# A change to a kernel

A Trainium2 kernel in raw Bass. Each change is traced through the code before it is run; then its result is given, and at the end why.

## The inputs

The reference program's inputs, by name, type and shape:

~~~text
x: float32 [64, 64, 256]
ctx_2048: float32 [64, 64, 256]
itok_BxS_0_1023: int32 [64, 64]
mask_BxS2_bk0: bool [64, 64]
L0_ffn_gate_w: float32 [32, 256]
L0_ffn_gate_bias: float32 [32]
L0_ffn_w1: float32 [32, 256, 128]
L0_ffn_w2: float32 [32, 128, 256]
L0_ffn_w3: float32 [32, 256, 128]
L0_ffn_shared_gate: float32 [256, 256]
L0_ffn_shared_up: float32 [256, 256]
L0_ffn_shared_down: float32 [256, 256]
L1_xattn_Wh: float32 [2, 128, 128]
L1_xattn_wg_w: float32 [256, 256]
L1_xattn_wo_w: float32 [256, 256]
L1_xattn_gn_gamma: float32 [256]
L1_xattn_gn_beta: float32 [256]
L1_ffn_in_gamma: float32 [256]
L1_ffn_in_beta: float32 [256]
L1_ffn_agg_w: float32 [256, 256]
L1_ffn_agg_b: float32 [256]
L1_ffn_pn_gamma: float32 [256]
L1_ffn_pn_beta: float32 [256]
L1_ffn_d1_w: float32 [256, 1024]
L1_ffn_d1_b: float32 [1024]
L1_ffn_d2_w: float32 [1024, 256]
L1_ffn_d2_b: float32 [256]
L1_ffn_bc_w: float32 [256, 256]
L1_ffn_bc_b: float32 [256]
L1_ffn_gate_w: float32 [256, 256]
L1_ffn_gate_b: float32 [256]
L1_ffn_out_gamma: float32 [256]
L1_ffn_out_beta: float32 [256]
L2_xattn_W_kvc: float32 [256, 64]
L2_xattn_W_dq: float32 [256, 96]
L2_xattn_W_uq: float32 [96, 2048]
L2_xattn_W_qr: float32 [96, 1024]
L2_xattn_W_uk: float32 [64, 2048]
L2_xattn_W_kr: float32 [64, 64]
L2_xattn_W_uv: float32 [64, 2048]
L2_xattn_W_o: float32 [2048, 256]
L2_ffn_w1: float32 [704, 256]
L2_ffn_w2: float32 [704, 256]
L2_ffn_w3: float32 [256, 704]
L3_xattn_gamma: float32 []
L3_ffn_gate_w: float32 [8, 256]
L3_ffn_w1: float32 [8, 256, 176]
L3_ffn_w2: float32 [8, 176, 256]
L3_ffn_w3: float32 [8, 256, 176]
L3_ffn_sw1: float32 [256, 176]
L3_ffn_sw2: float32 [176, 256]
L3_ffn_sw3: float32 [256, 176]
~~~

## The kernel

This version passes the check below. Parts that the changes do not touch are left out, as marked.

~~~python
from contextlib import ExitStack
import numpy as np
import concourse.bass as bass
from concourse import mybir
ALU = mybir.AluOpType
ACT = mybir.ActivationFunctionType
AX = mybir.AxisListType
F32 = mybir.dt.float32
BF16 = mybir.dt.bfloat16
I32 = mybir.dt.int32
U32 = mybir.dt.uint32
U8 = mybir.dt.uint8
P = 128
B, S, D = 64, 64, 256
N = B * S
NT = N // P
DK = D // P
LN_EPS = 1e-5
# ... lines 19 to 24 left out
EPS1, STEPS1, HID1 = 1e-6, 4, 1024
# ... lines 26 to 50 left out
class Chain:
    def __init__(self, eng, sem, start=0):
        self.eng, self.sem, self.start, self.n = eng, sem, start, 0
    def link(self, ins):
        self.n += 1
        ins.then_inc(self.sem, 1)
        self.eng.wait_ge(self.sem, self.start + self.n)
# ... lines 58 to 66 left out
    def put(name, v, rows=slice(0, P)):
# ... lines 68 to 95 left out
def open_sems(nc, ctx, names):
    OPENED.append(names)
    got = {n: nc.alloc_semaphore(f"{n}_{len(OPENED)}") for n in names.split()}
    HELD.extend(got.values())
    return got
# ... lines 101 to 114 left out
def newton_rstd(nc, c, link, src, mean, rstd, cols, eps):
# ... lines 116 to 118 left out
    mean, y = mean[:, cols], rstd[:, cols]
    row = lambda n: c.small[:, n, cols]
# ... lines 121 to 124 left out
    link(v.scalar_tensor_tensor(out=row(2), in0=row(0), scalar=0.25, in1=row(0), op0=ALU.mult, op1=ALU.mult))
    link(v.scalar_tensor_tensor(out=row(3), in0=row(1), scalar=1.0 / D, in1=row(2), op0=ALU.mult, op1=ALU.add))
    var, t = row(4), row(0)
    link(v.tensor_scalar(var, row(3), eps, None, ALU.add))
    link(v.tensor_scalar(t.bitcast(I32), var.bitcast(I32), 1, None, ALU.logical_shift_right))
    link(v.tensor_scalar(y.bitcast(I32), t.bitcast(I32), -1, RSQRT_SEED, ALU.mult, ALU.add))
    for _ in range(3):
# ... lines 132 to 151 stand in the diff
def transpose_tile(nc, c, bank, src):
    for k in range(DK):
        last = nc.tensor.transpose(bank[:, k * P:(k + 1) * P], src[:, k * P:(k + 1) * P], c.ident)
# ... lines 155 to 162 left out
def stage_l0_attention(nc, c):
    with ExitStack() as ctx:
        sb = lambda n, sh, dt=F32: ctx.enter_context(nc.sbuf_tensor(n, sh, dt))
        CTX, LEAD, KR, R, CH = 10, 3, 6, 3, 4
        PER = NT // CH
# ... lines 168 to 176 left out
        k_rest = sb("k_rest", [P, KR, D]); k_parts = sb("k_parts_a", [P, KR, 3, D], BF16)
# ... lines 178 to 184 stand in the diff
        block = ctx.enter_context(nc.Block())
# ... lines 186 to 248 left out
        def _(pool):
            def split(t):
# ... lines 251 to 254 left out
                nc.gpsimd.tensor_tensor(rest, src, upper(src), ALU.subtract).then_inc(s["a_split"], 1)
                pool.wait_ge(s["a_split"], t + 1)
                nc.gpsimd.tensor_copy(parts[:, 1, :], upper(rest))
                nc.gpsimd.tensor_tensor(parts[:, 2, :], rest, upper(rest), ALU.subtract).then_inc(s["k_low_ready"], 1)
            def turn(t):
                pool.wait_ge(s["rot_ready"], t + 1)
                wait(pool, "k_low_ready", t)
# ... lines 262 to 267 stand in the diff
            steps((0, split), (-1, turn))
        @block.tensor
        def _(pe):
            def features(t):
                pe.wait_ge(s["xn_ready"], t + 1)
                wait(pe, "feat_copied", t)
                transpose_tile(nc, c, feat, xn[:, t % R, :]).then_inc(s["feat_ready"], 1)
# ... lines 275 to 354 left out
        def _(dve):
# ... lines 356 to 362 left out
            def norm(t):
                if t == 0:
                    chunk_stats(0)
                    newton_rstd(nc, c, ch.link, c.bn, c.mean, c.rstd, slice(0, PER), LN_EPS)
                if t == PER:
                    for n in range(1, CH):
                        chunk_stats(n)
                    newton_rstd(nc, c, ch.link, c.bn, c.mean, c.rstd, slice(PER, NT), LN_EPS)
                wait(dve, "feat_ready", t + 1 - R)
                normalize(nc, c, xn[:, t % R, :], t).then_inc(s["xn_ready"], 1)
# ... lines 373 to 382 left out
            def soften(t):
                if t == 0:
                    dve.wait_ge(s["a_masks"], 32)
# ... lines 386 to 390 left out
# ... lines 391 to 397 stand in the diff
                dve.wait_ge(s["read_ready"], t + 1)
# ... lines 399 to 405 stand in the diff
                                           op0=ALU.mult, op1=ALU.add))
    ch.link(nc.vector.bn_stats(at_tile(c.bn, t), at_tile(c.x, t)))
    ch.eng.sem_inc(done, 1)
# ... lines 409 to 411 left out
def stage_l0_ffn(nc, c):
    with ExitStack() as ctx:
        sb = lambda n, sh, dt=F32: ctx.enter_context(nc.sbuf_tensor(n, sh, dt))
        NE, LATE, R, GROUP, HALF = NT * E0, NT // 2, 3, 4, NT // 2 * E0
# ... lines 416 to 435 left out
# ... lines 436 to 442 stand in the diff
# ... lines 443 to 452 left out
        def _(sp):
            for t in range(NT):
                sp.wait_ge(s["xn_ready"], t + 1)
                sp.dma_start(c.xn_rows[t * P:(t + 1) * P, 0:D], xn[:, t % R, :]).then_inc(s[xn_stored[t % R]], 16)
            sp.wait_ge(s["weighted"], 1)
            sp.dma_start(c.xn_rows[0:N, D:D + E0].rearrange("(t p) e -> p t e", p=P),
                         ta[:, :].rearrange("p (t e) -> p t e", e=E0)).then_inc(s["weights_stored"], 16)
            sp.wait_ge(s["ids_ready"], 1)
            sp.dma_start(c.slot_ids.rearrange("h p b -> p h b"), ids[:, :, :]).then_inc(s["ids_stored"], 16)
            sp.wait_ge(s["ids_stored"], 16)
            flat = c.slot_ids.rearrange("h p b -> (h p b)")
            sp.dma_start(c.idx[:, :], flat.rearrange("(g p) -> p g", p=P),
                         allow_slow_non_contiguous=True).then_inc(s["ids_back"], 16)
            sp.dma_start(c.slot_token[:, :], flat.rearrange("(e n) -> n e", n=CAP0),
                         allow_slow_non_contiguous=True).then_inc(s["ids_back"], 16)
            for n in range(R):
                sp.wait_ge(s[xn_stored[n]], 16 * len(range(n, NT, R)))
            sp.wait_ge(s["weights_stored"], 16)
            sp.wait_ge(s["ids_back"], 32)
        @block.gpsimd
        def _(pool):
            nc.gpsimd.memset(zeros_b[:, :], 0.0).then_inc(s["zero_set"], 1)
# ... lines 475 to 479 left out
                transpose_tile(nc, c, feat(t), xn[:, t % R, :]).then_inc(s["feat_ready"], 1)
# ... lines 481 to 597 left out
        def _(dve):
# ... lines 599 to 604 left out
            def norm(t):
                wait(dve, "feat_ready", t + 1 - R)
                wait(dve, xn_stored[t % R], 16 * (t // R))
                normalize(nc, c, xn[:, t % R, :], t).then_inc(s["xn_ready"], 1)
# ... lines 609 to 613 left out
                v.tensor_tensor(hT[:, t % 2, :], hid(t)[:, D:2 * D], sig[:, t % 2, :], ALU.mult).then_inc(s["hT_ready"], 1)
# ... lines 615 to 703 left out
            def number_slots():
# ... lines 705 to 708 left out
                row, tile = (found[:, :, :].rearrange("p (h v) b -> p h v b", v=2)[:, :, n, :] for n in range(2))
                blank = c.blank.unsqueeze(1).broadcast_to([P, 2, BB])
                v.tensor_scalar(taken[:, :, :], tile, 0.5, None, ALU.is_gt)
                ch.link(v.scalar_tensor_tensor(out=number[:, :, :], in0=tile, scalar=float(P), in1=row, op0=ALU.mult, op1=ALU.add))
                ch.link(v.scalar_tensor_tensor(out=number[:, :, :], in0=number[:, :, :], scalar=float(P), in1=blank,
                                               op0=ALU.subtract, op1=ALU.subtract))
                ch.link(v.tensor_tensor(number[:, :, :], number[:, :, :], taken[:, :, :], ALU.mult))
# ... lines 716 to 721 stand in the diff
                    product(t)
# ... lines 723 to 749 left out
def stage_l0_experts(nc, c):
    with ExitStack() as ctx:
        sb = lambda n, sh, dt=F32: ctx.enter_context(nc.sbuf_tensor(n, sh, dt))
        W, XG, XT, Y = 4, 6, 3, 4
# ... lines 754 to 761 left out
        block = ctx.enter_context(nc.Block())
# ... lines 763 to 771 left out
        def _(sp):
            for g in range(PAIRS0):
                wait(sp, "down_ready", g + 1 - W)
                sp.dma_start(w13[:, g % W, :, :, :].rearrange("p a k n -> p (a k n)"),
                             c.d["e0w13"][g]).then_inc(s[w_loaded[g % W]], 16)
                sp.dma_start(w2[:, g % W, :, :].rearrange("p a n -> p (a n)"),
                             c.d["e0w2"][g]).then_inc(s[w_loaded[g % W]], 16)
# ... lines 779 to 809 left out
                transpose_tile(nc, c, feat(g), xg[:, g % XG, 0:D]).then_inc(s["feat_ready"], 1)
# ... lines 811 to 824 left out
                nc.tensor.transpose(turned(g), hid[:, g % 2, :], c.ident).then_inc(s["turned_ready"], 1)
# ... lines 826 to 900 left out
        block = ctx.enter_context(nc.Block())
# ... lines 902 to 907 left out
        GR = NT // WIDE
# ... lines 909 to 912 left out
        def _(sp):
            def load(g):
                wait(sp, "m_summed", g + 1 - MR)
                for a, dst in enumerate((c.gate1[:, some(g), :], second[:, g % MR, :, :])):
                    sp.dma_start(dst, c.moe[a][0:N, :].rearrange("(n p) d -> p n d", p=P)[:, some(g), :]).then_inc(
                        s[f"m_loaded{g % MR}"], 16)
            load(0)
            sp.dma_start(wg[:, :, :], c.d["wg"].rearrange("(k p) n -> p k n", p=P)).then_inc(s["c_weights"], 16)
            load(1)
            for n, name in enumerate(("t1", "t2")):
                sp.dma_start(raw12[:, n, :].rearrange("p (k n) -> p k n", k=DK),
                             c.d[name].rearrange("(k p) n -> p k n", p=P)).then_inc(s["q_loaded"], 16)
            full = HID2 // P
            sp.dma_start(raw3[:, 0:full, :], c.d["t3"][0:full * P, :].rearrange("(k p) n -> p k n", p=P)).then_inc(s["q_loaded"], 16)
            sp.wait_ge(s["q_zero"], 1)
            sp.dma_start(raw3[0:HID2 - full * P, full, :], c.d["t3"][full * P:HID2, :]).then_inc(s["q_loaded"], 16)
            for g in range(2, GR):
                load(g)
            sp.wait_ge(s["q_loaded"], 64)
# ... lines 932 to 960 left out
                    transpose_tile(nc, c, feat(j), xn[:, j, :]).then_inc(s["feat_ready"], 1)
# ... lines 962 to 988 left out
        def _(act):
            for i in range(0, NT // WIDE):
                for j, t in token_loop(i, WIDE):
                    act.wait_ge(s["feat_ready"], ready(t, WIDE))
                    act.wait_ge(s["used_ready"], freed(t))
                    act.copy(xT[:, j, :, :].rearrange("p k n -> p (k n)"), feat(j)[:, 0:D]).then_inc(s["feat_copied"], 1)
                for j, t in token_loop(i, WIDE):
                    act.wait_ge(s["gate_ready"], ready(t, WIDE))
                    act.wait_ge(s["m_added"], t // WIDE + 1)
                    nc.scalar.activation(at_tile(c.gate1, t), gate(j)[:, 0:D], ACT.Relu).then_inc(s["gate_copied"], 1)
            act.wait_ge(s["mixT_ready"], 1)
            act.copy(c.mixT[:, :, :].rearrange("p h n -> p (h n)"), c.bank[0][:, 0:H1 * P])
# ... lines 1001 to 1059 left out
def stage_l1_mix(nc, c):
    with ExitStack() as ctx:
        sb = lambda n, sh, dt=F32: ctx.enter_context(nc.sbuf_tensor(n, sh, dt))
        PAIRS, RING = NT // 2, 3
        wo = sb("wo_m", [P, DK, D]); gamma = sb("gn_gamma", [P, DK]); beta = sb("gn_beta", [P, DK])
# ... lines 1065 to 1071 stand in the diff
        cols = lambda p: slice(2 * p, 2 * p + 2)
# ... lines 1073 to 1079 left out
        def _(sp):
            for dst, src in ((wo[:, :, :], c.d["wo"].rearrange("(k p) n -> p k n", p=P)),
                             (gamma[:, :], c.d["gng"]), (beta[:, :], c.d["gnb"])):
                sp.dma_start(dst, src).then_inc(s["m_weights"], 16)
        @block.gpsimd
        def _(pool):
            def power(p):
                pool.wait_ge(s["var_ready"], p + 1)
                nc.gpsimd.tensor_tensor(rs[:, cols(p)], ve[:, cols(p)], c.minus_half[:, 0:2],
                                        ALU.pow).then_inc(s["rstd_ready"], 1)
            def gated(p):
                pool.wait_ge(s["gained"], p + 1)
                flat = yT[:, p % RING, :, :, :].rearrange("p a k n -> p (a k n)")
                nc.gpsimd.tensor_tensor(flat, flat, c.gate1[:, cols(p), :].rearrange("p t n -> p (t n)"),
                                        ALU.mult).then_inc(s["yT_ready"], 1)
            for n in range(PAIRS + 2):
                if n < PAIRS:
                    power(n)
                if n >= 2:
                    gated(n - 2)
# ... lines 1100 to 1132 left out
        def _(act):
            def norm(p):
                act.wait_ge(s["shift_ready"], p + 1)
                wait(act, "turned_ready", p + 1 - RING)
                for a, t in enumerate(pair(p)):
                    last = nc.scalar.activation(y[:, p % RING, a, :], mixed(p)[:, a * D:(a + 1) * D], ACT.Identity,
                                                bias=shift[:, t:t + 1], scale=rs[:, t:t + 1])
                last.then_inc(s["normed"], 1)
            def gain(p):
# ... lines 1142 to 1147 left out
                last.then_inc(s["gained"], 1)
            act.wait_ge(s["m_weights"], 48)
            for n in range(1, PAIRS + 2):
                if n <= PAIRS:
                    norm(n - 1)
                if n >= 2:
# ... lines 1154 to 1160 stand in the diff
                for a, t in enumerate(pair(p)):
                    last = v.bn_stats(bn[:, t, :], mixed(p)[:, a * D:(a + 1) * D])
# ... lines 1163 to 1166 left out
                v.tensor_scalar(ve[:, cols(p)], mv[:, cols(p), 1], GN_EPS, None, ALU.add).then_inc(s["var_ready"], 1)
            def shifts(p):
                dve.wait_ge(s["rstd_ready"], p + 1)
                v.scalar_tensor_tensor(out=shift[:, cols(p)], in0=mv[:, cols(p), 0], scalar=-1.0, in1=rs[:, cols(p)],
                                       op0=ALU.mult, op1=ALU.mult).then_inc(s["shift_ready"], 1)
            def add(p):
                dve.wait_ge(s["out_ready"], p + 1)
                both = c.x[:, cols(p), :].rearrange("p t n -> p (t n)")
# ... lines 1175 to 1181 stand in the diff
                if n < PAIRS:
# ... lines 1183 to 1188 stand in the diff
        M = B
        FT = HID1 // P
        XT, TH, GR = 5, 2, NT // WIDE
        first = Carve(c.raw)
        agg = first.take(P, DK, D); d1 = first.take(P, DK, HID1); d2 = first.take(P, FT, D); bcw = first.take(P, DK, D)
        row = {n: first.take(M, 1, D)[:, 0, :] for n in ("in_gamma", "in_beta", "agg_b", "pn_gamma", "pn_beta", "d2_b", "bc_b")}
        last_x, n1, th = (first.take(M, 1, D)[:, 0, :] for _ in range(3))
# ... lines 1196 to 1200 left out
        d1b = sb("d1_b", [P, FT])
        bn = sb("bn_t", [M, 6]); mv = sb("mv_t", [M, 2]); ve = sb("ve_t", [M, 1]); rs = sb("rs_t", [M, 1])
        gw = sb("gw_g", [P, DK, D]); wide = {n: sb("g_" + n, [P, D]) for n in ("gate_b", "out_gamma", "out_beta")}
        xn = sb("xn_g", [P, NT, D]); gate = sb("gate_g", [P, NT, D]); xT = sb("xT_g", [P, XT, D])
        think = sb("think", [P, TH, WIDE, D])
# ... lines 1206 to 1212 stand in the diff
        NORMS = 2 + STEPS1
# ... lines 1214 to 1219 left out
        def wait(eng, sem, count):
            if count > 0:
# ... lines 1222 to 1237 stand in the diff
            sp.dma_start(c.think_rows[:, :], n1[:, :]).then_inc(s["t_stored"], 16)
            sp.wait_ge(s["t_stored"], 16)
            quarter = lambda n: slice(4 * n, 4 * n + 4)
# ... lines 1241 to 1276 left out
                nc.gpsimd.tensor_tensor(rs[:, :], ve[:, :], c.minus_half[0:M, 0:1], ALU.pow).then_inc(s["t_rstd"], 1)
# ... lines 1278 to 1296 left out
        def _(pe):
# ... lines 1298 to 1300 left out
                transpose_tile(nc, c, feat(t), xn[:, t, :]).then_inc(s["feat_ready"], 1)
            def linear(t):
                pe.wait_ge(s["feat_copied"], t + 1)
# ... lines 1304 to 1308 left out
            def tiles(w, kept=0):
                todo = list(share(w))
                features(todo[0])
                for n, t in enumerate(todo):
                    if n + 1 < len(todo):
# ... lines 1314 to 1322 stand in the diff
                pe.wait_ge(s["t_normed"], n + 1)
                for k in range(DK):
                    last = nc.tensor.transpose(c.bank[0][:, k * M:(k + 1) * M],
# ... lines 1326 to 1331 stand in the diff
                                                (bcw if n else agg)[:, k, :], start=(k == 0), stop=(k == DK - 1))
# ... lines 1333 to 1338 left out
                last.then_inc(s["t_up"], 1)
# ... lines 1340 to 1360 left out
        def _(act):
            def copies(w):
                for t in share(w):
                    act.wait_ge(s["feat_ready"], t + 1)
# ... lines 1365 to 1377 stand in the diff
                    last.then_inc(s["t_gelu"], 1)
            copies(NORMS + 1)
            for g in range(GR):
# ... lines 1381 to 1383 left out
            for g in range(GR):
                act.wait_ge(s["shift_ready"], g + 1)
# ... lines 1386 to 1397 left out
        def _(dve):
# ... lines 1399 to 1401 left out
            def norm(n, src, eps, gamma=None, beta=None):
                ch.link(v.bn_stats(bn[:, :], src[:, :]))
                ch.link(v.bn_aggr(mv[:, :], bn[:, :]))
                v.tensor_scalar(ve[:, :], mv[:, 1:2], eps, None, ALU.add).then_inc(s["t_var"], 1)
                dve.wait_ge(s["t_rstd"], n + 1)
                if gamma is None:
                    ch.link(v.tensor_scalar(n1[:, :], src[:, :], mv[:, 0:1], rs[:, :], ALU.subtract, ALU.mult))
                    return
                ch.link(v.scalar_tensor_tensor(out=n1[:, :], in0=src[:, :], scalar=mv[:, 0:1], in1=gamma[:, :],
                                               op0=ALU.subtract, op1=ALU.mult))
                v.scalar_tensor_tensor(out=n1[:, :], in0=n1[:, :], scalar=rs[:, :], in1=beta[:, :],
                                       op0=ALU.mult, op1=ALU.add).then_inc(s["t_normed"], 1)
# ... lines 1414 to 1427 left out
            def features(w):
                for t in share(w):
                    normalize(nc, c, xn[:, t, :], t).then_inc(s["xn_ready"], 1)
            def biased(w):
                for t in share(w):
                    dve.wait_ge(s["pre_ready"], t + 1)
# ... lines 1434 to 1449 stand in the diff
# ... lines 1450 to 1454 left out
                v.tensor_tensor(th[:, :], th[:, :], row["d2_b"][:, :], ALU.add).then_inc(s["t_added"], 1)
            dve.wait_ge(s["t_added"], 1 + STEPS1)
            dve.sem_inc(s["t_normed"], 1)
# ... lines 1458 to 1460 left out
            v.tensor_tensor(n1[:, :], c.bank[1][0:M, 0:D], row["bc_b"][:, :], ALU.add).then_inc(s["t_added"], 1)
# ... lines 1462 to 1474 left out
                v.tensor_scalar(ve_g[:, cols], mv_g[:, cols, 1], EPS1, None, ALU.add).then_inc(s["var_ready"], 1)
            def middle(g):
                cols = slice(WIDE * g, WIDE * g + WIDE)
                dve.wait_ge(s["rstd_ready"], g + 1)
                v.scalar_tensor_tensor(out=shift[:, cols], in0=mv_g[:, cols, 0], scalar=-1.0, in1=rs_g[:, cols],
                                       op0=ALU.mult, op1=ALU.mult).then_inc(s["shift_ready"], 1)
            def back(g):
                for t in group(g):
# ... lines 1483 to 1485 left out
# ... lines 1486 to 1495 stand in the diff
                    middle(g)
def stage_l2_attention(nc, c):
    with ExitStack() as ctx:
        sb = lambda n, sh, dt=F32: ctx.enter_context(nc.sbuf_tensor(n, sh, dt))
# ... lines 1500 to 1504 left out
# ... lines 1505 to 1511 stand in the diff
        block = ctx.enter_context(nc.Block())
        def halves(t, n):
            return 2 * t + n + 1 + 2 * CREDIT
# ... lines 1515 to 1568 left out
                transpose_tile(nc, c, feat(j), xn[:, j, :]).then_inc(s["feat_ready"], 1)
# ... lines 1570 to 1642 left out
        def _(act):
            def norm(t):
                if t >= NT:
                    return
                act.wait_ge(s["feat_ready"], freed(t))
                nc.scalar.activation(xn[:, t % 2, :], c.x[:, t, :], ACT.Identity, bias=c.shift[:, t:t + 1],
                                     scale=c.rstd[:, t:t + 1]).then_inc(s["xn_ready"], 1)
# ... lines 1650 to 1693 left out
            act.wait_ge(s["l_zero"], 1)
            norm(0)
            norm(1)
            features(0)
            features(1)
# ... lines 1699 to 1704 stand in the diff
                j = t % 2
# ... lines 1706 to 1715 left out
        def _(dve):
# ... lines 1717 to 1754 left out
            def softened(t, j):
                for n in range(2):
# ... lines 1757 to 1762 stand in the diff
            back(0, 0)
            with dve.Fori(0, NT // 2 - 1) as i:
# ... lines 1765 to 1770 stand in the diff
def stage_l2_ternary(nc, c):
    with ExitStack() as ctx:
        sb = lambda n, sh, dt=F32: ctx.enter_context(nc.sbuf_tensor(n, sh, dt))
        HW = FT2 * P
        w12, w3 = c.w12, c.w3
# ... lines 1776 to 1782 stand in the diff
        def feat(j): return c.bank[4 * j]
# ... lines 1784 to 1827 left out
                transpose_tile(nc, c, feat(j), xn[:, j, :]).then_inc(s["feat_ready"], 1)
# ... lines 1829 to 1900 left out
        def _(dve):
            v = nc.vector
            def norm(t, j):
                dve.wait_ge(s["feat_ready"], freed(t))
                normalize(nc, c, xn[:, j, :], t).then_inc(s["xn_ready"], 1)
            def x_rest(t, j):
# ... lines 1907 to 1909 left out
                v.tensor_tensor(rest[:, j, :], xT[:, j, :], upper(xT[:, j, :]), ALU.subtract).then_inc(s["rest_ready"], 1)
            def hidden(t, j):
                dve.wait_ge(s["sig_ready"], ready(t))
# ... lines 1913 to 1915 left out
            def hidden_rest(t, j):
                dve.wait_ge(s["hT_ready"], ready(t))
                dve.wait_ge(s["down_ready"], freed(t))
                v.tensor_tensor(hrest[:, j, :], hT[:, j, :], upper(hT[:, j, :]), ALU.subtract).then_inc(s["hrest_ready"], 1)
# ... lines 1920 to 1930 stand in the diff
# ... lines 1931 to 1934 left out
# ... lines 1935 to 1940 stand in the diff
                add(t, j)
            run(dve, before, step, step_before_last, last_step)
def stage_l3_attention(nc, c):
    with ExitStack() as ctx:
        sb = lambda n, sh, dt=F32: ctx.enter_context(nc.sbuf_tensor(n, sh, dt))
        R = 9 * DQ3
        BUF, LEAD, QU = 4, 2, 4
# ... lines 1948 to 1951 left out
        rows = sb("rows_3", [8 * H3, BUF, P], BF16)
# ... lines 1953 to 1960 left out
# ... lines 1961 to 1967 stand in the diff
# ... lines 1968 to 1977 left out
        def tile_ready(t):
            return t + 1 + BUF
# ... lines 1980 to 2062 left out
            pool.sem_inc(s["used_ready"], 2 * QU)
# ... lines 2064 to 2084 left out
                nc.gpsimd.tensor_tensor(es[:, n, :], e[:, n, 0, :], e[:, n, 1, :], ALU.add).then_inc(s["sum_ready"], 1)
# ... lines 2086 to 2100 left out
                pool.wait_ge(s["rec_ready"], tile_ready(a.t))
# ... lines 2102 to 2260 left out
        def _(dve):
# ... lines 2262 to 2274 left out
            def norm(a):
                wait(dve, "high_ready", a.t - 1)
                wait(dve, "rest_ready", a.t - 1)
                normalize(nc, c, xq[:, a.n % 2, :], a.t).then_inc(s["xq_ready"], 1)
            def stats(a):
                dve.wait_ge(s["x_done"], tile_ready(a.t))
                v.bn_stats(at_tile(c.bn, a.t), at_tile(c.x, a.t))
            def tile(a):
                for i in range(QU):
                    for r in range(4):
# ... lines 2285 to 2288 left out
                        if (i, r) == (0, 2) and a.exists(-2):
# ... lines 2290 to 2295 stand in the diff
            for n in range(2):
                norm(At(0, n))
            v.memset(k[64:R + 2, 0:BUF, :].bitcast(F32), PAIR_OF_ONES).then_inc(s["key_ones_set"], 1)
            for n in range(2, AHEAD):
                norm(At(0, 0).to(n))
            for n in range(LEAD):
                for i in range(QU):
                    for r in range(4):
# ... lines 2304 to 2309 stand in the diff
def stage_l3_moe(nc, c):
    with ExitStack() as ctx:
        sb = lambda n, sh, dt=F32: ctx.enter_context(nc.sbuf_tensor(n, sh, dt))
        GR, PER, RING = NT // WIDE, 3, 5
# ... lines 2314 to 2335 left out
        y = sb("y_3", [P, GOT, D]); parts = sb("parts_y3", [P, SUMS, TOP3, D])
# ... lines 2337 to 2343 stand in the diff
                      + " ".join(sent_out + got_in + y_out + parts_in))
        block = ctx.enter_context(nc.Block())
# ... lines 2346 to 2452 left out
                    transpose_tile(nc, c, early(t), sent[:, slot(t), :]).then_inc(s["feat_read"], 1)
# ... lines 2454 to 2482 left out
                    pe.wait_ge(s["feat_copied"], tile(u) + 1)
# ... lines 2484 to 2501 left out
                transpose_tile(nc, c, feat(n), got[:, n % GOT, 0:D]).then_inc(s["feat_ready"], 1)
# ... lines 2503 to 2594 left out
        def _(dve):
# ... lines 2596 to 2694 left out
            def combine(t):
# ... lines 2696 to 2704 left out
                last.then_inc(s["sum_ready"], 1)
            norms(0)
            norms(1)
            v.memset(cand[:, :, E3:E3 + pad], BIG)
# ... lines 2709 to 2714 stand in the diff
                i, m = u // PER, u % PER
# ... lines 2716 to 2740 left out
def layers(nc, c):
    with ExitStack() as tern:
# ... lines 2743 to 2749 stand in the diff
    with ExitStack() as keys:
        c.keysT = keys.enter_context(nc.sbuf_tensor("keysT", [P, N], F32))
        c.kvc = keys.enter_context(nc.sbuf_tensor("kvc", [P, NT, KVC], F32))
        with ExitStack() as kv:
            res = lambda n, sh, dt=F32: kv.enter_context(nc.sbuf_tensor(n, sh, dt))
# ... lines 2755 to 2761 left out
            by_rows = lambda name: c.d[name].rearrange("(k p) n -> p k n", p=P)
            c.first_weights = ((c.wg0, by_rows("g0w")), (c.wgu[:, :, 0:FS0], by_rows("s0g")),
# ... lines 2764 to 2770 stand in the diff
                stage_l0_ffn(nc, c)
                stage_l0_experts(nc, c)
            recycle(nc)
            c.gate1 = res("gate1", [P, NT, D])
# ... lines 2775 to 2797 stand in the diff
    HELD.clear()
    OPENED.clear()
    c.d = d
    with ExitStack() as ctx:
# ... lines 2802 to 2804 left out
        c.bn = sb("bn_all", [P, NT, 6])
        c.mean = sb("mean_all", [P, NT])
        c.rstd = sb("rstd_all", [P, NT])
        c.small = sb("small", [P, 5, NT])
        c.minus_half = sb("minus_half", [P, NT])
        c.const = sb("const_sb", [P, CONST_W])
        part = lambda n: c.const[:, CONSTS[n][0]:CONSTS[n][1]]
        c.ident, c.cos, c.sin, c.before, c.iota = (part(n) for n in ("ident", "cos", "sin", "before", "iota"))
        c.moe = [nc.dram_tensor(f"moe_rows{a}", (NX, D), F32, kind="Internal").ap() for a in range(2)]
        c.think_rows = nc.dram_tensor("think_rows", (B, D), F32, kind="Internal").ap()
# ... lines 2815 to 2878 left out
~~~

## The check

Each version is built for the chip and then run in the instruction-level simulator with its race detector on. The run must end, and the outputs must be finite and agree with the reference within bounds. A version can fail by a data race, a semaphore race, a deadlock, NaN or inf, wrong values, a read of memory that it has not written, or a refusal by the build. The simulator fills memory that was never written with NaN and refuses most reads of bytes that still belong to an earlier tile.

## Change 1, to the kernel above

~~~diff
--- before.py
+++ after.py
@@ -132,20 +132,12 @@
         link(v.scalar_tensor_tensor(out=t, in0=y, scalar=-0.5, in1=y, op0=ALU.mult, op1=ALU.mult))
         link(v.tensor_tensor(t, t, var, ALU.mult))
         link(v.scalar_tensor_tensor(out=y, in0=t, scalar=1.5, in1=y, op0=ALU.add, op1=ALU.mult))
-def finish_stats(nc, c, tag, eps=LN_EPS, shift=None):
-    with ExitStack() as ctx:
-        s = open_sems(nc, ctx, f"{tag}_chain {tag}_half_set")
-        block = ctx.enter_context(nc.Block())
-        @block.vector
-        def _(dve):
-            ch = Chain(dve, s[f"{tag}_chain"])
-            newton_rstd(nc, c, ch.link, c.bn, c.mean, c.rstd, slice(0, NT), eps)
-            if shift is not None:
-                nc.vector.scalar_tensor_tensor(out=shift, in0=c.mean[:, :], scalar=-1.0, in1=c.rstd[:, :],
-                                               op0=ALU.mult, op1=ALU.mult)
-        @block.gpsimd
-        def _(pool):
-            nc.gpsimd.memset(c.minus_half[:, :], -0.5).then_inc(s[f"{tag}_half_set"], 1)
+EARLY, LATE4 = slice(0, NT - 4), slice(NT - 4, NT)
+def finish_stats(nc, c, ch, cols, shift=None):
+    newton_rstd(nc, c, ch.link, c.bn, c.mean, c.rstd, cols, LN_EPS)
+    if shift is not None:
+        ch.link(nc.vector.scalar_tensor_tensor(out=shift[:, cols], in0=c.mean[:, cols], scalar=-1.0, in1=c.rstd[:, cols],
+                                               op0=ALU.mult, op1=ALU.mult))
 def normalize(nc, c, out, t):
     return nc.vector.tensor_scalar(out, at_tile(c.x, t), c.mean[:, bass.ds(t, 1)], c.rstd[:, bass.ds(t, 1)],
                                    ALU.subtract, ALU.mult)
@@ -178,7 +170,7 @@
         ctx_loaded = [f"ctx_loaded{n}" for n in range(CTX)]
         k_stored = [f"k_stored{n}" for n in range(KR)]
         x_loaded = [f"x_loaded{n}" for n in range(CH)]
-        s = open_sems(nc, ctx, "consts_loaded a_weights a_masks a_pre a_gram a_wk a_prob_zero a_chain a_split "
+        s = open_sems(nc, ctx, "stat_chain half_set consts_loaded a_weights a_masks a_pre a_gram a_wk a_prob_zero a_chain a_split "
                       "xn_ready feat_ready feat_copied v_ready v_copied keys_ready key_copied rot_ready keys_done "
                       "scores_ready soft_ready prob_ready probT_ready probT_copied read_ready x_done k_low_ready zero_set zeroed f_weights "
                       + " ".join(ctx_loaded + k_stored + x_loaded))
@@ -262,6 +254,7 @@
                 nc.gpsimd.tensor_tensor(c.keysT[64:P, t * P:(t + 1) * P], rot[64:P, t % R, 0, :], rot[64:P, t % R, 1, :],
                                         ALU.add).then_inc(s["keys_done"], 1)
                 pool.wait_ge(s["keys_done"], t + 1)
+            nc.gpsimd.memset(c.minus_half[:, :], -0.5).then_inc(s["half_set"], 1)
             nc.gpsimd.memset(prob[:, :, :], 0.0).then_inc(s["a_prob_zero"], 1)
             nc.gpsimd.memset(zero[:, :], 0.0).then_inc(s["zero_set"], 1)
             pool.wait_ge(s["zero_set"], 1)
@@ -391,7 +384,10 @@
                 ch.link(v.scalar_tensor_tensor(out=sc[:, t % R, :], in0=att(t)[:, 0:S], scalar=D ** -0.5,
                                                in1=drop[:, t, :], op0=ALU.mult, op1=ALU.add))
                 v.tensor_reduce(nmax[:, t:t + 1], sc[:, t % R, :], AX.X, ALU.max, negate=True).then_inc(s["soft_ready"], 1)
+            sch = Chain(dve, s["stat_chain"])
             def add(t):
+                if t == NT - 3:
+                    finish_stats(nc, c, sch, EARLY)
                 dve.wait_ge(s["prob_ready"], t + 1)
                 ch.link(v.reciprocal(rec[:, t:t + 1], tot[:, t:t + 1]))
                 ch.link(v.tensor_tensor(rec[:, t:t + 1], rec[:, t:t + 1], any_valid[:, t:t + 1], ALU.mult))
@@ -399,7 +395,9 @@
                 v.scalar_tensor_tensor(out=c.x[:, t, :], in0=att(t)[:, 0:D], scalar=rec[:, t:t + 1], in1=c.x[:, t, :],
                                        op0=ALU.mult, op1=ALU.add).then_inc(s["x_done"], 1)
                 dve.wait_ge(s["x_done"], t + 1)
-                v.bn_stats(c.bn[:, t, :], c.x[:, t, :])
+                last = v.bn_stats(c.bn[:, t, :], c.x[:, t, :])
+                if t == NT - 4:
+                    sch.link(last)
             steps((-2, norm), (1 - LEAD, rotate), (2, add), (0, soften))
 def add_and_stats(nc, c, ch, t, psum, scale, done):
     ch.link(nc.vector.scalar_tensor_tensor(out=at_tile(c.x, t), in0=psum, scalar=scale, in1=at_tile(c.x, t),
@@ -436,7 +434,7 @@
         found = sb("found", [P, 4, BB]); ids = sb("ids", [P, 2, BB], I32)
         taken = sb("taken", [P, 2, BB]); number = sb("number", [P, 2, BB])
         xn_stored = [f"xn_stored{n}" for n in range(R)]
-        s = open_sems(nc, ctx, "zero_set xn_ready feat_ready feat_copied hid_ready sig_ready hT_ready logit_ready "
+        s = open_sems(nc, ctx, "stat_chain zero_set xn_ready feat_ready feat_copied hid_ready sig_ready hT_ready logit_ready "
                       "score_ready down_ready x_done b_chain r_chain r_chosen r_counts weighted weights_stored hot_ready val_ready "
                       "hot_used s_done ids_ready ids_stored ids_back " + " ".join(xn_stored))
         block = ctx.enter_context(nc.Block())
@@ -716,6 +714,7 @@
                 v.tensor_tensor(ids[:, :, :], number[:, :, :], blank, ALU.add).then_inc(s["ids_ready"], 1)
             norm(0)
             norm(1)
+            finish_stats(nc, c, Chain(dve, s["stat_chain"]), LATE4)
             for t in range(LATE + 1):
                 if t < LATE:
                     norm(t + 2)
@@ -1065,7 +1064,7 @@
         bn = sb("bn_m", [P, NT, 6]); mv = sb("mv_m", [P, NT, 2])
         ve = sb("ve_m", [P, NT]); rs = sb("rs_m", [P, NT]); shift = sb("shift_m", [P, NT])
         y = sb("y_m", [P, RING, 2, D]); yT = sb("yT_m", [P, RING, 2, DK, P])
-        s = open_sems(nc, ctx, "m_weights mixed_ready var_ready rstd_ready shift_ready normed turned_ready gained yT_ready "
+        s = open_sems(nc, ctx, "stat_chain m_weights mixed_ready var_ready rstd_ready shift_ready normed turned_ready gained yT_ready "
                       "out_ready x_done mix_chain")
         block = ctx.enter_context(nc.Block())
         pair = lambda p: (2 * p, 2 * p + 1)
@@ -1154,7 +1153,7 @@
                     gain(n - 2)
         @block.vector
         def _(dve):
-            ch = Chain(dve, s["mix_chain"])
+            ch, sch = Chain(dve, s["mix_chain"]), Chain(dve, s["stat_chain"])
             v = nc.vector
             def stats(p):
                 dve.wait_ge(s["mixed_ready"], p + 1)
@@ -1175,7 +1174,9 @@
                 v.tensor_tensor(both, out(p)[:, :], both, ALU.add).then_inc(s["x_done"], 1)
                 dve.wait_ge(s["x_done"], p + 1)
                 for t in pair(p):
-                    v.bn_stats(c.bn[:, t, :], c.x[:, t, :])
+                    last = v.bn_stats(c.bn[:, t, :], c.x[:, t, :])
+                if p == PAIRS - 3:
+                    sch.link(last)
             for n in range(PAIRS + 4):
                 if 1 <= n <= PAIRS:
                     shifts(n - 1)
@@ -1183,6 +1184,8 @@
                     stats(n)
                 if n >= 4:
                     add(n - 4)
+                if n == PAIRS + 1:
+                    finish_stats(nc, c, sch, EARLY)
 def stage_l1_think(nc, c):
     with ExitStack() as ctx:
         sb = lambda n, sh, dt=F32: ctx.enter_context(nc.sbuf_tensor(n, sh, dt))
@@ -1206,7 +1209,7 @@
         bn_g = sb("bn_g", [P, NT, 6]); mv_g = sb("mv_g", [P, NT, 2])
         ve_g = sb("ve_g", [P, NT]); rs_g = sb("rs_g", [P, NT]); shift = sb("shift_g", [P, NT])
         think_loaded = [f"think_loaded{n}" for n in range(TH)]
-        s = open_sems(nc, ctx, "t_loaded t_last t_stored t_chain t_var t_rstd t_normed t_turned t_turn_copied t_up t_gelu "
+        s = open_sems(nc, ctx, "stat_chain stats_done t_loaded t_in t_agg g_bias t_last t_stored t_chain t_var t_rstd t_normed t_turned t_turn_copied t_up t_gelu "
                       "t_down t_added g_weights g_rows xn_ready feat_ready feat_copied pre_ready biased_ready lifted gated_ready scaled_ready "
                       "var_ready rstd_ready shift_ready norm_ready gain_ready g_chain l_weights l_pre seg_loaded seg_chain " + " ".join(think_loaded))
         block = ctx.enter_context(nc.Block())
@@ -1222,16 +1225,26 @@
                 eng.wait_ge(s[sem], count)
         @block.sync
         def _(sp):
+            rows = lambda name: sp.dma_start(row[name][:, :], c.d["f1_" + name].broadcast_to([M, D]))
+            by_rows = lambda name: c.d["f1_" + name].rearrange("(k p) n -> p k n", p=P)
+            sp.dma_start(gw[:, :, :], by_rows("gate_w")).then_inc(s["g_weights"], 16)
             for b in range(2):
                 sp.dma_start(last_x[32 * b:32 * b + 32, :], c.x[64 * b + 63:64 * b + 64, :, :]).then_inc(s["t_last"], 16)
-            sp.dma_start(gw[:, :, :], c.d["f1_gate_w"].rearrange("(k p) n -> p k n", p=P)).then_inc(s["g_weights"], 16)
-            sp.dma_start(wide["gate_b"][:, :], c.d["f1_gate_b"].broadcast_to([P, D])).then_inc(s["g_weights"], 16)
+            for name in ("in_gamma", "in_beta"):
+                rows(name).then_inc(s["t_in"], 16)
+            sp.dma_start(wide["gate_b"][:, :], c.d["f1_gate_b"].broadcast_to([P, D])).then_inc(s["g_bias"], 16)
+            sp.dma_start(agg[:, :, :], by_rows("agg_w")).then_inc(s["t_agg"], 16)
+            rows("agg_b").then_inc(s["t_agg"], 16)
+            sp.dma_start(d1[:, :, :], by_rows("d1_w")).then_inc(s["t_loaded"], 16)
+            for name in ("pn_gamma", "pn_beta"):
+                rows(name).then_inc(s["t_loaded"], 16)
+            sp.dma_start(d1b[:, :], c.d["f1_d1_b"]).then_inc(s["t_loaded"], 16)
+            sp.dma_start(d2[:, :, :], by_rows("d2_w")).then_inc(s["t_loaded"], 16)
+            rows("d2_b").then_inc(s["t_loaded"], 16)
+            sp.dma_start(bcw[:, :, :], by_rows("bc_w")).then_inc(s["t_loaded"], 16)
+            rows("bc_b").then_inc(s["t_loaded"], 16)
+            sp.wait_ge(s["stats_done"], 1)
             sp.dma_start(c.seg_i, c.d["seg"]).then_inc(s["seg_loaded"], 16)
-            for name, dst in row.items():
-                sp.dma_start(dst[:, :], c.d["f1_" + name].broadcast_to([M, D])).then_inc(s["t_loaded"], 16)
-            for dst, name in ((agg, "agg_w"), (d1, "d1_w"), (d2, "d2_w"), (bcw, "bc_w")):
-                sp.dma_start(dst[:, :, :], c.d["f1_" + name].rearrange("(k p) n -> p k n", p=P)).then_inc(s["t_loaded"], 16)
-            sp.dma_start(d1b[:, :], c.d["f1_d1_b"]).then_inc(s["t_loaded"], 16)
             for name in ("out_gamma", "out_beta"):
                 sp.dma_start(wide[name][:, :], c.d["f1_" + name].broadcast_to([P, D])).then_inc(s["g_rows"], 16)
             sp.wait_ge(s["t_added"], 2 + STEPS1)
@@ -1314,9 +1327,8 @@
                         features(todo[n + 1])
                     if n < len(todo) - kept:
                         linear(t)
-            pe.wait_ge(s["g_weights"], 32)
+            pe.wait_ge(s["g_weights"], 16)
             tiles(0)
-            pe.wait_ge(s["t_loaded"], 16 * (5 + len(row)))
             for n in range(2 + STEPS1):
                 kept = 2 if 1 <= n <= STEPS1 else 0
                 tiles(n + 1, kept)
@@ -1326,6 +1338,10 @@
                                                (th if n == 1 + STEPS1 else n1)[:, k * P:(k + 1) * P], c.ident[0:M, 0:M])
                 last.then_inc(s["t_turned"], 1)
                 pe.wait_ge(s["t_turn_copied"], n + 1)
+                if n == 0:
+                    pe.wait_ge(s["t_agg"], 32)
+                if n == 1:
+                    pe.wait_ge(s["t_loaded"], 128)
                 if n in (0, 1 + STEPS1):
                     for k in range(DK):
                         last = nc.tensor.matmul(c.bank[1][0:M, 0:D], nT[:, k * M:(k + 1) * M],
@@ -1365,13 +1381,13 @@
                     wait(act, "pre_ready", t + 1 - XT)
                     act.copy(xT[:, t % XT, :], feat(t)).then_inc(s["feat_copied"], 1)
             copies(0)
-            act.wait_ge(s["t_loaded"], 16 * (5 + len(row)))
             for n in range(2 + STEPS1):
                 copies(n + 1)
                 act.wait_ge(s["t_turned"], n + 1)
                 act.copy(nT[:, :], c.bank[0][:, 0:DK * M]).then_inc(s["t_turn_copied"], 1)
                 if 1 <= n <= STEPS1:
                     act.wait_ge(s["t_up"], n)
+                    act.wait_ge(s["t_loaded"], 128)
                     for f in range(FT):
                         last = nc.scalar.activation(hT[:, f, :], c.bank[2][:, f * M:(f + 1) * M], ACT.Gelu,
                                                     bias=d1b[:, f:f + 1])
@@ -1434,16 +1450,21 @@
                     v.tensor_tensor(gate[:, t, :], lin(t), wide["gate_b"][:, :], ALU.add).then_inc(s["biased_ready"], 1)
             features(0)
             features(1)
-            dve.wait_ge(s["g_weights"], 32)
+            sch = Chain(dve, s["stat_chain"])
+            finish_stats(nc, c, sch, LATE4)
+            dve.sem_inc(s["stats_done"], 1)
+            dve.wait_ge(s["t_last"], 32)
+            norm(0, last_x, LN_EPS)
+            dve.wait_ge(s["t_in"], 32)
+            norm(1, n1, EPS1, row["in_gamma"], row["in_beta"])
+            dve.wait_ge(s["g_bias"], 16)
             biased(0)
-            dve.wait_ge(s["t_last"], 32)
-            dve.wait_ge(s["t_loaded"], 16 * (5 + len(row)))
-            norm(0, last_x, LN_EPS)
-            norm(1, n1, EPS1, row["in_gamma"], row["in_beta"])
             features(2)
             biased(1)
+            dve.wait_ge(s["t_agg"], 32)
             dve.wait_ge(s["t_down"], 1)
             v.tensor_tensor(th[:, :], c.bank[1][0:M, 0:D], row["agg_b"][:, :], ALU.add).then_inc(s["t_added"], 1)
+            dve.wait_ge(s["t_loaded"], 128)
             for n in range(1, 1 + STEPS1):
                 dve.wait_ge(s["t_added"], n)
                 norm(1 + n, th, EPS1, row["pn_gamma"], row["pn_beta"])
@@ -1486,10 +1507,14 @@
                     last = v.tensor_tensor(c.x[:, t, :], c.x[:, t, :], gate[:, t, :], ALU.add)
                 gch.link(last)
                 for t in group(g):
-                    v.bn_stats(c.bn[:, t, :], c.x[:, t, :])
+                    last = v.bn_stats(c.bn[:, t, :], c.x[:, t, :])
+                if g == GR - 2:
+                    sch.link(last)
             for g in range(GR + 1):
                 if g < GR:
                     front(g)
+                if g == GR:
+                    finish_stats(nc, c, sch, EARLY, c.shift)
                 if g >= 1:
                     back(g - 1)
                 if g < GR:
@@ -1505,7 +1530,7 @@
         sc = sb("sc_l", [P, LANES, H2, S]); scT = sb("scT_l", [P, LANES, HP, P])
         mx = sb("mx_l", [P, LANES, H2]); sm = sb("sm_l", [P, LANES, H2])
         rd = sb("rd_l", [P, LANES, HP, P])
-        s = open_sems(nc, ctx, "l_zero xn_ready feat_ready feat_copied qc_ready qc_copied q_ready "
+        s = open_sems(nc, ctx, "stat_chain stats_done l_zero xn_ready feat_ready feat_copied qc_ready qc_copied q_ready "
                       "nope_copied rope_done rope_added kv_ready key_ready scores_ready max_ready shifted_ready exp_ready sum_ready prob_ready turned_ready "
                       "turned_copied read_ready read_copied out_ready x_done masked summed")
         def bank(j, n): return c.bank[4 * j + n]
@@ -1699,6 +1724,7 @@
             norm(2)
             compress(0)
             compress(1)
+            act.wait_ge(s["stats_done"], 1)
             nope(0, 0)
             values(0, 0)
             for t in range(NT):
@@ -1757,6 +1783,9 @@
                     maxima(t, j, n)
                 for n in range(2):
                     sums(t, j, n)
+            sch = Chain(dve, s["stat_chain"])
+            finish_stats(nc, c, sch, LATE4, c.shift)
+            dve.sem_inc(s["stats_done"], 1)
             rope(0, 0)
             softened(0, 0)
             rope(1, 1)
@@ -1765,6 +1794,8 @@
                 step(2 * i + 1, 1)
                 step(2 * i + 2, 0)
             softened(NT - 1, 1)
+            dve.wait_ge(s["sum_ready"], halves(NT - 1, 1))
+            finish_stats(nc, c, sch, EARLY)
             back(NT - 1, 1)
             stats(NT - 2)
             stats(NT - 1)
@@ -1776,7 +1807,7 @@
         xn = sb("xn_t", [P, LANES, D]); xT = sb("xT_t", [P, LANES, D]); rest = sb("rest_t", [P, LANES, D])
         low = sb("low_t", [P, LANES, D], BF16); sig = sb("sig_t", [P, LANES, HID2]); hT = sb("hT_tern", [P, LANES, HW])
         hrest = sb("hrest_t", [P, LANES, HW]); hlow = sb("hlow_t", [P, LANES, HW], BF16)
-        s = open_sems(nc, ctx, "pad_set xn_ready feat_ready feat_copied rest_ready "
+        s = open_sems(nc, ctx, "stat_chain pad_set xn_ready feat_ready feat_copied rest_ready "
                       "low_ready up_ready sig_ready h_ready turned_ready hT_ready hrest_ready hlow_ready down_ready "
                       "x_done add_chain")
         block = ctx.enter_context(nc.Block())
@@ -1920,11 +1951,13 @@
             def add(t, j):
                 dve.wait_ge(s["down_ready"], ready(t))
                 add_and_stats(nc, c, Chain(dve, s["add_chain"], 2 * t), t, out(j), 1.0, s["x_done"])
+            sch = Chain(dve, s["stat_chain"])
             def before():
                 norm(0, 0)
                 norm(1, 1)
                 x_rest(0, 0)
                 x_rest(1, 1)
+                finish_stats(nc, c, sch, LATE4)
                 hidden(0, 0)
             def step(t, j):
                 norm(t + 2, j)
@@ -1935,6 +1968,7 @@
             def step_before_last(t, j):
                 hidden_rest(t, j)
                 hidden(t + 1, 1 - j)
+                finish_stats(nc, c, sch, EARLY)
                 add(t, j)
             def last_step(t, j):
                 hidden_rest(t, j)
@@ -1961,7 +1995,7 @@
         rows_loaded = [f"rows_loaded{n}" for n in range(BUF)]
         unit_sems = "scores_ready max_ready turned_ready exp_ready sum_ready"
         tile_sems = "max_high max_split max_turned rows_ready val_ready out_copied rec_ready on_ready x_done"
-        s = open_sems(nc, ctx, "pe_passed pool_passed sp_passed act_passed dve_passed key_ones_set pool_ones_set val_zeroed ones_zeroed ones_set used_ready "
+        s = open_sems(nc, ctx, "stat_chain pe_passed pool_passed sp_passed act_passed dve_passed key_ones_set pool_ones_set val_zeroed ones_zeroed ones_set used_ready "
                       "gamma_loaded scaled xq_ready high_ready rest_ready mid_ready low_ready "
                       + unit_sems + " " + tile_sems + " " + " ".join(qk_loaded + rows_loaded + vt_loaded + stored))
         block = ctx.enter_context(nc.Block())
@@ -2290,6 +2324,8 @@
                             stats(a.to(-2))
                         if (i, r) == (1, 2) and a.exists(AHEAD):
                             norm(a.to(AHEAD))
+            sch = Chain(dve, s["stat_chain"])
+            finish_stats(nc, c, sch, LATE4)
             v.tensor_scalar(c.rstd[:, :], c.rstd[:, :], float(np.float32(DQ3) ** np.float32(-0.5)), None,
                             ALU.mult).then_inc(s["scaled"], 1)
             dve.wait_ge(s["scaled"], 1)
@@ -2304,6 +2340,8 @@
                         maxima(At(0, n), i, r)
             run(dve, tile)
             end = At(NT // BUF - 1, BUF - 1)
+            dve.wait_ge(s["rec_ready"], tile_ready(end.t) - 1)
+            finish_stats(nc, c, sch, EARLY)
             invert(end)
             stats(end.to(-1))
             stats(end)
@@ -2337,7 +2375,7 @@
         ring = lambda name, n: [f"{name}{j}" for j in range(n)]
         sent_out, got_in, y_out, parts_in = (ring("sent_out", RING), ring("got_in", GOT), ring("y_out", GOT),
                                              ring("parts_in", SUMS))
-        s = open_sems(nc, ctx, "g3_loaded w3_shared w3_loaded r3_numbers r3_pads r3_chain xn_ready feat_read feat_copied logit_ready "
+        s = open_sems(nc, ctx, "stat_chain g3_loaded w3_shared w3_loaded r3_numbers r3_pads r3_chain xn_ready feat_read feat_copied logit_ready "
                       "score_ready score_turned chosen_ready counted ranked sent_ready tables_ready spare_out pads_out "
                       "xT_ready feat_ready hidden_ready sig_ready hid_ready turned_ready hT_ready "
                       "down_ready out_done sum_chain sum_ready out_stored "
@@ -2709,6 +2747,7 @@
             v.memset(many[:, :], float(N))
             v.tensor_copy(ones_b[:, :], c.cos_one)
             ch.link(v.tensor_copy(before_b[:, :], c.before))
+            finish_stats(nc, c, Chain(dve, s["stat_chain"]), LATE4)
             norms(2)
             dve.wait_ge(s["r3_numbers"], 5)
             for u in range(FIRST):
@@ -2743,7 +2782,6 @@
         c.w12 = tern.enter_context(nc.sbuf_tensor("w12", [P, 2, DK * HID2], BF16))
         c.w3 = tern.enter_context(nc.sbuf_tensor("w3q", [P, FT2, D], BF16))
         first_layers(nc, c)
-        finish_stats(nc, c, "st5")
         stage_l2_ternary(nc, c)
     last_layer(nc, c)
 def first_layers(nc, c):
@@ -2764,7 +2802,6 @@
                                (c.wgu[:, :, FS0:2 * FS0], by_rows("s0u")), (c.wd, by_rows("s0d")),
                                (c.bias0, c.d["g0b"].broadcast_to([P, E0])))
             stage_l0_attention(nc, c)
-            finish_stats(nc, c, "st1")
             with ExitStack() as moe:
                 l0 = lambda n, sh, dt=F32: moe.enter_context(nc.sbuf_tensor(n, sh, dt))
                 c.idx = l0("slot_idx", [P, PAIRS0], I32); c.slot_token = l0("slot_token", [CAP0, E0], I32)
@@ -2775,23 +2812,19 @@
             c.mixT = res("mixT", [P, H1, P])
             stage_l1_scores(nc, c)
             stage_l1_mix(nc, c)
-        finish_stats(nc, c, "st3")
         with ExitStack() as l2:
             res = lambda n, sh, dt=F32: l2.enter_context(nc.sbuf_tensor(n, sh, dt))
             c.raw = res("raw_weights", [P, RAW])
             c.wdq = res("wdq", [P, DK, QC]); c.wq = res("wq_abs", [QC, H2, P]); c.wvo = res("wvo", [P, H2 // 2, D])
             c.seg_i, c.seg, c.seg_lo = c.small[:, 2, :].bitcast(I32), c.small[:, 0, :], c.small[:, 1, :]
             c.drop = res("drop_l", [P, NT, S], U8)
+            c.shift = res("shift_l", [P, NT])
             stage_l1_think(nc, c)
             recycle(nc)
-            c.shift = res("shift_l", [P, NT])
-            finish_stats(nc, c, "st4", shift=c.shift[:, :])
             stage_l2_attention(nc, c)
 def last_layer(nc, c):
     recycle(nc)
-    finish_stats(nc, c, "st6")
     stage_l3_attention(nc, c)
-    finish_stats(nc, c, "st7")
     stage_l3_moe(nc, c)
 def build_program(nc, d):
     c = Core()
~~~

### Trace

1. The hunks, in the diff's order.
- `finish_stats` loses its own Block, semaphores and Pool memset. It now runs `newton_rstd` on `cols`, through a caller's Chain; `EARLY` is columns 0..27 and `LATE4` is 28..31 (NT = 32). It touches c.bn, c.mean, c.rstd, c.small and the optional shift.
- l0_attention: `stat_chain` and `half_set`, a Pool memset of `c.minus_half`, and EARLY inside `add(29)`.
- l0_ffn: LATE4 after `norm(1)`.
- l1_mix: EARLY after `add(13)`.
- l1_think: DMA order and semaphores split into `g_weights`, `g_bias`, `t_in`, `t_agg`, `t_loaded`; LATE4, `stats_done`; norms moved ahead of `biased(0)`; EARLY with `c.shift`.
- l2_attention: LATE4 with shift, `stats_done` for ScalarE, and EARLY at the end.
- l2_ternary: LATE4 in `before`, EARLY in `step_before_last`.
- l3_attention: LATE4 before scaling, EARLY before `invert(end)`.
- l3_moe: LATE4.
- Calls st1, st3, st4, st5, st6, st7 go; `shift_l` is allocated before think.

2. Do the pairs replace each removed call? st1: attention EARLY, ffn LATE4. st3: mix, think. st4: think, l2_attention. st5: l2_attention, ternary. st6: ternary, l3_attention. st7: l3_attention, moe. In each pair the columns are 28 + 4 = 32. `newton_rstd` already took slices such as `slice(0, PER)`, so a sliced call is not a new form. All six old calls used LN_EPS.

3. l0_attention. `steps((-2, norm), ..., (2, add), ...)` places `add(29)` at step 31, when norm's index would be 33; norm(31) ran at step 29. So no later norm reads the overwritten mean and rstd, and the earlier reads are followed on VectorE by linked operations that VectorE waits for before EARLY. Is bn 0..27 complete? `if t == NT - 4: sch.link(last)` waits for tile 28's bn_stats, after all earlier ones. The Trainium skill's VectorE page says DRAIN does not make a same-engine read safe, so this semaphore wait is what closes it. Every Newton operation shown is linked too.

4. `minus_half` was written by each removed block. Now only `nc.gpsimd.memset(c.minus_half[:, :], -0.5)` in the first stage writes it. The buffer is allocated once in the outer context as `sb("minus_half", [P, NT])`, and its first printed readers, the Pool `pow` in l1_mix and think, run stages later. An unwaited `half_set` harms nothing.

5. l0_ffn. The only tiles normalized before LATE4 are 0 and 1, whose columns attention finished. Tile 28 is normalized inside the later loop. Its new bn values come from a later stage's adds, issued after LATE4 read the old ones. This holds.

6. l1_mix. PAIRS = 16; at n = 17 `add(13)` gives tiles 26 and 27, and `p == PAIRS - 3` links its last bn_stats. Then EARLY reads columns 0..27. The stage's own statistics are in `mv`, `ve` and `rs`, so the overwritten c.mean and c.rstd have no printed reader here.

7. think, semaphore counts. `g_weights`: one DMA, wait 16. `g_bias`: one, 16. `t_in`: two, 32. `t_agg`: agg and agg_b, 32. `t_loaded`: d1, pn_gamma, pn_beta, d1b, d2, d2_b, bcw, bc_b = 8, hence 128. Each wait is for the full total, so a DMA's partial increments cannot satisfy it early. All seven names of `row` are loaded.
Consumers: PE waits 32 on `t_agg` at n = 0 and 128 at n = 1, before the d1 matmul. ScalarE waits 128 before reading `d1b`. VectorE waits `t_in` before norm(1), `g_bias` before biased(0), `t_agg` before agg_b and 128 before pn_gamma.

8. think, is there a cycle? SP waits for `stats_done`; VectorE raises it after features(0), features(1) and LATE4, which wait on nothing from SP. `last_x`, in_gamma and in_beta are issued before that SP wait. norm(0) and norm(1) need only Pool's `t_rstd`; PE may stall for biased(0) meanwhile, but no printed wait leads from those norms back to PE. Pool's lines before the `pow` are left out.

9. think, aliasing. `c.seg_i` is c.small row 2, and seg and seg_lo are rows 0 and 1. LATE4 uses these rows, so the seg DMA must follow: `sp.wait_ge(s["stats_done"], 1)` does that, since every Newton link was waited before `dve.sem_inc`. EARLY later overwrites the rows at the end of think. Could another engine still read seg? The mask code under `seg_chain` is left out. If it is on VectorE and linked through `seg_chain`, VectorE's own waits order it. After think nothing may need seg, because old st4 overwrote the same rows before l2_attention. This remains an open risk.

10. think, EARLY. With WIDE = 4 (the value itself is not printed; `quarter` uses groups of 4), GR = 8. back(6) covers 24..27 and links at `g == GR - 2`. At g = 8 finish_stats runs before back(7). All features were issued earlier. `c.shift` is now allocated before think, 128 bytes per partition; the total cannot be formed.

11. l2_attention. ScalarE uses rstd and shift columns 0, 1, 2 before its `stats_done` wait; VectorE writes only 28..31 then. Later norms follow the wait, so norm(28) sees LATE4. At the end EARLY overwrites rstd columns 0..27 that ScalarE read. The wait `sum_ready >= halves(31, 1)` is 64 + 2·CREDIT; the last tile's sums depend on its features and thus on ScalarE's norm(31), after norm(27). The same dependency goes through VectorE's softened work for tile 31, which follows stats for 0..27. Tail calls `stats(30)` and `stats(31)` show the loop had reached 29. Whether `sum_ready` carries the credit is in left-out lines; `halves` is the stage's own formula for half-tile counts.

12. ternary. `before` finishes LATE4 before step(0) calls norm(2). At `step_before_last`, t = 30, adds through 29 have passed, each linking its bn_stats in `add_and_stats`; norms ended at step 29 with norm(31). `sch.n` continues across both calls, so its thresholds keep increasing.

13. l3_attention. LATE4 precedes the scaling of all of c.rstd and every norm. At the end `tile_ready(31) - 1` = 35 is tile 30's `rec_ready`; Pool waits on the same semaphore with `tile_ready(a.t)`, so the credit convention applies. Only `invert(end)` is left after the wait, so tile 30's inversion is already issued and cannot deadlock. stats(27) precedes it by queue order. EARLY recomputes rstd columns 0..27 from bn and moe's LATE4 recomputes 28..31 before they are read, so the scaling does not carry into moe's norms.

14. moe. norms(0) and norms(1) come before LATE4; with groups of four they read 0..7. The other norms follow. Semaphore totals change little: six blocks of two are removed, against single names added.

15. Forecast. No fault is certain in the printed lines. The riskiest new access is EARLY in l2_attention overwriting rstd that ScalarE read; VectorE's waits on ScalarE's work in the last tile's sums, ahead of `dve.wait_ge(s["sum_ready"], halves(NT - 1, 1))`, close it. The leftover risks are the hidden seg readers (a data race) and the unprinted credit of `sum_ready`. A pass is expected.

Verdict before the run: it passes the check (chance of passing: 77 in 100).

### Result

The version passed the check. It also gave the right result on a Trainium2 chip.

## Why change 1 passed

A near version failed with a data race:

~~~text
RaceCondition: Single-core race (core 0)
READ(bn_all) without proper synchronization with prior op WRITE(bn_all) which is DVE instruction #1015, but this READ is only synchronized with DVE instructions through #1014.
Prior Instruction I-7155 : DVE BNStats wait:S[x_done_5]>=14 out=[dt.float32@bn_all_set+156:[[192, 128], [1, 6]]] in=[dt.float32@x_all_set+6656:[[8192, 128], [1, 256]]] 
Current Instruction I-7157 : DVE TensorTensor out=[dt.float32@mean_all_set:[[32, 128], [1, 28]]] in=[dt.float32@bn_all_set+1:[[192, 128], [6, 28]], dt.float32@bn_all_set+4:[[192, 128], [6, 28]]] op=AluOpType.add 
~~~

From that version to this one (the hunks that bear on the fault; 4 others are left out):

~~~diff
--- before.py
+++ after.py
@@ -1152,5 +1154,5 @@
         @block.vector
         def _(dve):
-            ch = Chain(dve, s["mix_chain"])
+            ch, sch = Chain(dve, s["mix_chain"]), Chain(dve, s["stat_chain"])
             v = nc.vector
             def stats(p):
@@ -1173,5 +1175,7 @@
                 dve.wait_ge(s["x_done"], p + 1)
                 for t in pair(p):
-                    v.bn_stats(c.bn[:, t, :], c.x[:, t, :])
+                    last = v.bn_stats(c.bn[:, t, :], c.x[:, t, :])
+                if p == PAIRS - 3:
+                    sch.link(last)
             for n in range(PAIRS + 4):
                 if 1 <= n <= PAIRS:
@@ -1179,8 +1183,8 @@
                 if n < PAIRS:
                     stats(n)
-                if n == PAIRS + 2:
-                    finish_stats(nc, c, Chain(dve, s["stat_chain"]), EARLY)
                 if n >= 4:
                     add(n - 4)
+                if n == PAIRS + 1:
+                    finish_stats(nc, c, sch, EARLY)
 def stage_l1_think(nc, c):
     with ExitStack() as ctx:
~~~

The place most likely to break is a VectorE read of `c.bn` straight after VectorE wrote it. In `stage_l1_mix`, `add(13)` issues `bn_stats` for tiles 26 and 27, then EARLY reads columns 0 to 27.

The skill page on VectorE gives the deciding rule: program order and DRAIN do not make a same-engine read-after-write safe; a semaphore does. Here `if p == PAIRS - 3:` followed by `sch.link(last)` waits for tile 27's `bn_stats`. That write is issued after tile 26's, so its completion covers both.

The near version ran `finish_stats` with an unlinked Chain at the same point between `add(13)` and `add(14)`. The message names that pair. I-7155 writes `bn_all` at element 156, which is 26 × 6, from x at 6656, which is 26 × 256. It waits for `x_done_5` at 14, so p = 13. I-7157 then reads 28 columns and was synchronized only through #1014, likely the `x_done` add before the statistics. Moving the call to `n == PAIRS + 1` does not by itself order anything; the link does.

Before the change, `finish_stats` ran in a Block of its own after `stage_l1_mix`; that separation protected the read.

The trace in hindsight. Step 6 decided it: it named the `PAIRS - 3` link and the read of columns 0 to 27.

Step 3 is false in "this semaphore wait is what closes it". For tiles 0 to 27 the wait `dve.wait_ge(s["x_done"], t + 1)` at t = 28 already waits for a VectorE instruction issued after tile 27's `bn_stats`, so the read of columns 0 to 27 does not depend on the link.

Step 14 is false in "against single names added": attention adds two names, think five and l2_attention two. In all 14 are added against 12 removed.

The pass settles steps 9 and 11 for the simulator: the hidden seg readers and the `sum_ready` credit raise no fault there. Steps 8, 9, 11 and 13 rested partly on left-out lines, and the group size in steps 10 and 14 was assumed.

To carry over. When a VectorE reduction over statistics moves from a separate block to directly behind the VectorE instructions that write them, check that a semaphore wait covers the last write in the range read.
